# A change to a kernel

A Trainium2 kernel in raw Bass. Each change is traced through the code before it is run; then its result is given, and at the end why.

## The inputs

The reference program's inputs, by name, type and shape:

~~~text
x: float32 [64, 64, 128]
ctx_1024: float32 [64, 64, 128]
L0_xattn_Wq: float32 [64, 64]
L0_xattn_bq: float32 [64]
L0_xattn_Wk: float32 [64, 64]
L0_xattn_bk: float32 [64]
L0_xattn_Wv: float32 [64, 64]
L0_xattn_bv: float32 [64]
L0_xattn_Wo: float32 [64, 64]
L0_xattn_bo: float32 [64]
L0_ffn_Wq: float32 [128, 128]
L0_ffn_Wk: float32 [128, 128]
L0_ffn_Wv: float32 [128, 128]
L0_ffn_Wo: float32 [128, 128]
L0_ffn_Wff: float32 [128, 128]
L1_xattn_Wq: float32 [128, 128]
L1_xattn_bq: float32 [128]
L1_xattn_Wk: float32 [128, 128]
L1_xattn_bk: float32 [128]
L1_xattn_Wv: float32 [128, 128]
L1_xattn_bv: float32 [128]
L1_xattn_Wo: float32 [128, 128]
L1_xattn_bo: float32 [128]
L1_ffn_gate_w: float32 [8, 128]
L1_ffn_w1: float32 [8, 128, 352]
L1_ffn_w2: float32 [8, 352, 128]
L1_ffn_w3: float32 [8, 128, 352]
L2_xattn_Wq: float32 [128, 512]
L2_xattn_Wk: float32 [128, 512]
L2_xattn_Wv: float32 [128, 512]
L2_xattn_Wo: float32 [512, 128]
L2_xattn_bo: float32 [128]
L2_ffn_Wr: float32 [128, 8]
L2_ffn_br: float32 [8]
L2_ffn_W1: float32 [8, 128, 512]
L2_ffn_b1: float32 [8, 512]
L2_ffn_W2: float32 [8, 512, 128]
L2_ffn_b2: float32 [8, 128]
L3_xattn_Wq1: float32 [128, 128]
L3_xattn_Wk1: float32 [128, 128]
L3_xattn_Wv1: float32 [128, 128]
L3_xattn_Wq2: float32 [128, 128]
L3_xattn_Wk2: float32 [128, 128]
L3_xattn_Wv2: float32 [128, 128]
L3_xattn_fc1_w: float32 [128, 128]
L3_xattn_fc1_b: float32 [128]
L3_xattn_fc2_w: float32 [128, 128]
L3_xattn_fc2_b: float32 [128]
L3_xattn_ln1_g: float32 [128]
L3_xattn_ln1_b: float32 [128]
L3_xattn_ln2_g: float32 [128]
L3_xattn_ln2_b: float32 [128]
L3_xattn_ln3_g: float32 [128]
L3_xattn_ln3_b: float32 [128]
L3_ffn_W_r: float32 [128, 128]
L3_ffn_W_k: float32 [128, 128]
L3_ffn_W_v: float32 [128, 128]
L3_ffn_mu_r: float32 [128]
L3_ffn_mu_k: float32 [128]
~~~

## The kernel

This version passes the check below. Parts that the changes do not touch are left out, as marked.

~~~python
from contextlib import ExitStack
import numpy as np
import concourse.bass as bass
from concourse import mybir
F32 = mybir.dt.float32
BF16 = mybir.dt.bfloat16
U32 = mybir.dt.uint32
I32 = mybir.dt.int32
ALU = mybir.AluOpType
ACT = mybir.ActivationFunctionType
AX = mybir.AxisListType.X
P = 128
B, T, D = 64, 64, 128
NT = B // 2
NTOK = B * T
E = 8
# ... lines 17 to 20 left out
CHUNK = 256
# ... lines 22 to 29 left out
def pipeline(eng, n, steps, straight=False, period=2):
# ... lines 31 to 35 left out
        for lag, fn in steps:
# ... lines 37 to 47 left out
def done(eng, sem, u, per=1):
    eng.wait_ge(sem, per * u + per)
def free(eng, sem, u, bufs=2, per=1):
    if isinstance(u, int) and u < bufs:
        return
    eng.wait_ge(sem, per * u + (per - per * bufs))
def landed(eng, sems, u, p):
    eng.wait_ge(sems[p], 8 * u + (16 - 8 * p))
def pack_layout():
    cols = {}
    at = 0
    for name, n in PACK:
        cols[name] = (at, n)
        at += n
    return cols, at
PACK = [
    ("ident", 128), ("mask4", 4), ("minus12", 4), ("ones4", 128), ("maskB", 8), ("cos", 128), ("sin", 128),
    ("a0_wq", 128), ("a0_wqr", 128), ("a0_wk", 128), ("a0_wkr", 128), ("a0_wv", 128), ("a0_wo", 128),
# ... lines 66 to 72 stand in the diff
    ("a2_wq", 512), ("a2_wk", 512), ("a2_wv", 512), ("a2_wo", 512), ("a2_bo", 128),
    ("f2_wr", 8), ("f2_br", 8),
    ("a3_wq1", 128), ("a3_wk1", 128), ("a3_wv1", 128), ("a3_wq2", 128), ("a3_wk2", 128),
    ("a3_wv2", 128), ("a3_fc1", 128), ("a3_fc2", 128), ("a3_b1", 1), ("a3_b2", 128),
    ("a3_g1", 128), ("a3_c1", 128), ("a3_g2", 128), ("a3_c2", 128), ("a3_g3", 128), ("a3_c3", 128),
    ("f3_wr", 128), ("f3_wk", 128), ("f3_wv", 128), ("f3_mr", 1), ("f3_mk", 1),
]
COLS, PACKW = pack_layout()
FIRST = COLS["ones"][0]
IN_FLIGHT = 4
HEADS = 16
GH = 8
class Net:
# ... lines 86 to 88 left out
    def w(self, name, lo=0, hi=None):
        at, n = COLS[name]
        return self.W[:, at + lo:at + (n if hi is None else hi)]
def opener(net, ctx, stage):
    nc = net.nc
    net.stale, net.current = net.current, []
    def sb(name, shape, dt=F32):
        return ctx.enter_context(nc.sbuf_tensor(f"{stage}_{name}", shape, dt))
    def ps(name, shape, dt=F32):
        return ctx.enter_context(nc.psum_tensor(f"{stage}_{name}", shape, dt))
    def sem(name):
        net.current.append(ctx.enter_context(nc.semaphore(f"{stage}_{name}")))
        return net.current[-1]
    return sb, ps, sem
def clear_stale(net, sp):
    for sem in net.stale:
        sp.sem_clear(sem)
class Bank:
    def __init__(self, n, uses):
        self.n, self.uses, self.order = n, uses, list(uses)
    def take(self, pe, name, u):
        at = self.order.index(name)
        lag = self.uses[name][0]
        before = [(m, u + lag - self.uses[m][0] - (k >= at)) for k, m in enumerate(self.order)]
# ... lines 113 to 119 left out
    def reader_done(self, pe, m, u):
        _, sem, per, nth = self.uses[m]
        pe.wait_ge(sem, per * u + nth)
class LayerNorm:
    def __init__(self, net, sb, sem, xn, xn_used, ready=None):
        self.net, self.xn, self.xn_used = net, xn, xn_used
# ... lines 126 to 129 left out
        self.half = sb("ln_half", [P, 2])
        self.s_half = sem("ln_half")
# ... lines 132 to 135 left out
        self.s_xn = sem("xn")
    def setup(self, pool):
        self.net.nc.gpsimd.memset(self.half[:, 0:1], -0.5).then_inc(self.s_half, 1)
        self.net.nc.gpsimd.memset(self.half[:, 1:2], LN_EPS).then_inc(self.s_half, 1)
        pool.wait_ge(self.s_half, 2)
    def vector_stats(self, dve, u, p):
        nc = self.net.nc
        if self.ready:
            done(dve, self.ready, u)
        free(dve, self.s_moments, u)
        if not isinstance(u, int):
            self.moments_waits(dve, u - 1)
        nc.vector.bn_stats(self.stats[:, p, :], self.net.X[:, u, :]).then_inc(self.s_stats, 1)
# ... lines 149 to 152 left out
    def vector_moments(self, dve, u, p):
        if isinstance(u, int):
            self.moments_waits(dve, u)
        self.net.nc.vector.bn_aggr(self.moments[:, p, :], self.stats[:, p, :]).then_inc(self.s_moments, 1)
    def pool_rstd(self, pool, u, p):
        nc = self.net.nc
        done(pool, self.s_moments, u)
        free(pool, self.s_xn, u)
        nc.gpsimd.tensor_tensor(self.rstd[:, p, 0:1], self.moments[:, p, 1:2], self.half[:, 1:2],
                                ALU.add).then_inc(self.s_vareps, 1)
        done(pool, self.s_vareps, u)
        nc.gpsimd.tensor_tensor(self.rstd[:, p, 1:2], self.rstd[:, p, 0:1], self.half[:, 0:1],
                                ALU.pow).then_inc(self.s_rstd, 1)
    def vector_apply(self, dve, u, p):
        done(dve, self.s_moments, u)
        done(dve, self.s_rstd, u)
        free(dve, self.xn_used, u)
        self.net.nc.vector.tensor_scalar(self.xn[:, p, :], self.net.X[:, u, :], self.moments[:, p, 0:1],
                                         self.rstd[:, p, 1:2], ALU.subtract, ALU.mult
                                         ).then_inc(self.s_xn, 1)
def load_stage(net):
    nc = net.nc
    with ExitStack() as ctx:
        _, _, sem = opener(net, ctx, "load")
        s_first, s_zero = sem("weights"), sem("zero")
# ... lines 178 to 197 left out
def attention0_stage(net):
    nc, X, w = net.nc, net.X, net.w
    SCALE = 8 ** -0.5
    SG, HG, DEEP = 4, 4, 8
    with ExitStack() as ctx:
        sb, ps, sem = opener(net, ctx, "a0")
        xn = sb("xn", [P, 2, D])
# ... lines 205 to 211 left out
        V = sb("V", [P, 2, SG, 160])
        PT = sb("PT", [P, 2, SG, HG, D])
        mx = sb("mx", [P, 2, SG, HG])
# ... lines 215 to 220 left out
        rden = sb("rden", [P, D])
        zT = sb("zT", [P, 2, D])
        S = ps("S", [P, 2, 512])
# ... lines 224 to 227 left out
        pY = ps("pY", [P, 512])
# ... lines 229 to 233 left out
        s_proj, s_v, s_vs = sem("proj"), sem("v"), sem("v_out")
        s_cos, s_sin, s_rot, s_qk, s_msk = sem("cos"), sem("sin"), sem("rot"), sem("qk"), sem("masked")
        s_S, s_mx, s_split = sem("scores"), sem("max"), sem("split")
        s_mt, s_mts, s_ST, s_exp = sem("max_t"), sem("max_t_out"), sem("scores_t"), sem("exp")
        s_o, s_rd, s_zn, s_y, s_x = sem("o"), sem("rden"), sem("zn"), sem("y"), sem("x")
        ln = LayerNorm(net, sb, sem, xn, s_proj)
# ... lines 240 to 244 left out
                def fn(u, p):
                    free(sp, reader, u)
                    sp.dma_start(tile[:, p % 2, :], net.dram["ctx"][2 * u:2 * u + 2] if isinstance(u, int)
                                 else net.dram["ctx"][bass.ds(2 * u, 2)]).then_inc(sems[p % 2], 16)
# ... lines 249 to 294 left out
            nc.vector.tensor_copy(identb[:, :], w("ident")).then_inc(s_tb, 1)
# ... lines 296 to 308 left out
                def fn(u, p):
                    dve.wait_ge(s_S, 2 * u + half + 1)
                    free(dve, s_split, u, per=5)
                    nc.vector.tensor_reduce(mx[:, p % 2, 2 * half:2 * half + 2],
                                            S[:, :, :].rearrange("p g (h k) -> p g h k", k=D), AX, ALU.max
                                            ).then_inc(s_mx, 1)
# ... lines 315 to 331 left out
        def _(act):
# ... lines 333 to 337 left out
            def spread(u, p):
                done(act, s_qk, u)
                free(act, s_ST, u, bufs=DEEP, per=2)
                for j in range(HG):
                    i = nc.scalar.activation(qkM[:, p, :, j, :], qk[:, p], ACT.Copy,
                                             scale=w("mask4")[:, j:j + 1])
                i.then_inc(s_msk, 1)
            def exps(nth):
                def fn(u, p):
                    half = 1 - nth
                    act.wait_ge(s_ST, 2 * u + nth + 1)
                    free(act, s_o, u)
                    nc.scalar.activation(PT[:, p % 2, 2 * half:2 * half + 2].rearrange("p g h k -> p g (h k)"),
                                         ST[:, :, :], ACT.Exp, scale=SCALE).then_inc(s_exp, 1)
                return fn
            def take_v(u, p):
                done(act, s_v, u)
                free(act, s_o, u)
                dst = V[:, p % 2].rearrange("p g (h c) -> p g h c", c=40)[:, :, :, 0:8]
# ... lines 357 to 361 left out
        def _(pe):
# ... lines 363 to 367 left out
            def project(u, p):
# ... lines 369 to 375 left out
                nc.tensor.matmul(pQ[:, 3, :], w("a0_wkr"), cK[:, q, :], start=True, stop=True
                                 ).then_inc(s_proj, 1)
            def scores(half):
                def fn(u, p):
                    done(pe, s_msk, u)
                    if not (isinstance(u, int) and 2 * u + half == 0):
                        pe.wait_ge(s_mx, 2 * u + half)
                    for b in range(2):
                        r = slice(64 * half + 32 * b, 64 * half + 32 * b + 32)
                        i = nc.tensor.matmul(S[:, b, :], qk[r, p, 0, :],
                                             qkM[r, p, 1].rearrange("p h k -> p (h k)"),
                                             start=True, stop=True)
                    i.then_inc(s_S, 1)
                return fn
# ... lines 390 to 393 left out
            def scores_t(nth):
                def fn(u, p):
                    half = 1 - nth
                    if not (isinstance(u, int) and 2 * u + nth == 0):
                        pe.wait_ge(s_exp, 2 * u + nth)
                    for b in range(2):
                        at = 64 * half + 32 * b
# ... lines 401 to 405 left out
                    for j in range(HG):
                        for b in range(2):
                            at = 64 * half + 32 * b
# ... lines 409 to 413 left out
            def values(u, p):
# ... lines 415 to 417 left out
                nc.tensor.matmul(pV, cV[:, p % 2, :], w("a0_wv"), start=True, stop=True).then_inc(s_v, 1)
            def product_v(u, p):
                done(pe, s_exp, u, per=2)
                done(pe, s_vs, u)
                free(pe, s_zn, u, bufs=1)
                q = p % 2
                ones4 = w("ones4").rearrange("p (h c) -> p h c", h=HG)
                for n in range(2):
                    for j in range(HG):
                        for g in range(SG):
                            r = slice(32 * g, 32 * g + 32)
                            i = nc.tensor.matmul(pO[r, D * n:D * n + D], ones4[:, j, :] if n else V[:, q, g, 32 * j:32 * j + 32],
                                                 PT[:, q, g, j, :], start=j == 0, stop=j == HG - 1)
                i.then_inc(s_o, 1)
            def output(u, p):
                done(pe, s_zn, u)
                free(pe, s_x, u, bufs=1)
                nc.tensor.matmul(pY[:, 0:D], w("a0_wo"), zT[:, p % 2, :], start=True, stop=True
                                 ).then_inc(s_y, 1)
            pipeline(pe, NT, [(6, scores(0)), (9, scores_t(0)), (8, transpose_max), (10, product_v),
                              (6, scores(1)), (9, scores_t(1)), (11, output), (8, values), (3, project)],
                     period=DEEP)
# ... lines 440 to 469 stand in the diff
        def _(sp):
            clear_stale(net, sp)
# ... lines 472 to 618 stand in the diff
    with ExitStack() as ctx:
        sb, ps, sem = opener(net, ctx, "n0")
        sq = sb("squares", [P, PART, D])
        root = sb("root", [P, 2, NT])
        inv = sb("inv", [P, 2, NT])
        s_sq, s_ss, s_rt, s_v, s_m, s_g, s_x = [sem(n) for n in (
            "squares", "sums", "root", "factor", "scaled", "gelu", "x")]
# ... lines 626 to 632 left out
        def _(pool):
            for k in range(4):
                pool.wait_ge(s_ss, k)
                nc.gpsimd.tensor_tensor(sq[:, :, :], part(Y, k), part(Y, k), ALU.mult).then_inc(s_sq, 1)
        @block.vector
        def _(dve):
            for k in range(4):
                dve.wait_ge(s_sq, k + 1)
# ... lines 641 to 643 left out
            nc.vector.tensor_scalar(root[:, 0], root[:, 0], L2_EPS, None, ALU.max).then_inc(s_v, 1)
            dve.wait_ge(s_v, 1)
            nc.vector.reciprocal(inv[:, 0], root[:, 0]).then_inc(s_v, 1)
            dve.wait_ge(s_v, 2)
            nc.vector.tensor_tensor(root[:, 1], root[:, 1], inv[:, 0], ALU.mult).then_inc(s_v, 1)
            dve.wait_ge(s_v, 3)
            nc.vector.tensor_scalar(root[:, 1], root[:, 1], L2_EPS, None, ALU.max).then_inc(s_v, 1)
            dve.wait_ge(s_v, 4)
            nc.vector.reciprocal(inv[:, 1], root[:, 1]).then_inc(s_v, 1)
            dve.wait_ge(s_v, 5)
            nc.vector.tensor_tensor(inv[:, 0], inv[:, 0], inv[:, 1], ALU.mult).then_inc(s_v, 1)
            dve.wait_ge(s_v, 6)
            for k in range(4):
                f = inv[:, 0, PART * k:PART * k + PART].unsqueeze(2).broadcast_to([P, PART, D])
                nc.vector.tensor_tensor(part(Y, k), part(Y, k), f, ALU.mult).then_inc(s_m, 1)
            for k in range(4):
                dve.wait_ge(s_g, k + 1)
                nc.vector.tensor_tensor(part(X, k), part(X, k), part(Y, k), ALU.add).then_inc(s_x, 1)
        @block.scalar
        def _(act):
            act.wait_ge(s_ss, 4)
            nc.scalar.activation(root[:, :, :], net.norms[:, :, :], ACT.Sqrt).then_inc(s_rt, 1)
            for k in range(4):
                act.wait_ge(s_m, k + 1)
                nc.scalar.activation(part(Y, k), part(Y, k), ACT.Gelu).then_inc(s_g, 1)
def attention1_stage(net):
    nc, X, w = net.nc, net.X, net.w
    SCALE = 8 ** -0.5
    with ExitStack() as ctx:
        sb, ps, sem = opener(net, ctx, "a1")
        xn = sb("xn", [P, 2, D])
        xT = sb("xT", [P, 2, P])
        cK = sb("cK", [P, 2, P])
        cV = sb("cV", [P, 2, P])
        blk = sb("blk", [P, 2, 2, P])
        spread = sb("spread", [P, 2, 2, GH, T])
        Pr = sb("Pr", [P, 2, 2, GH * T])
        mx = sb("mx", [P, 2, 2, GH])
        V = sb("V", [P, 2, 2, 8, 2, 9])
        PT = sb("PT", [P, 2, 8, P])
        zn = sb("zn", [P, 2, D])
        zT = sb("zT", [P, 2, P])
        rden = sb("rden", [P, 2, HEADS, 1])
        allow = sb("allow", [P, T], BF16)
        identb = sb("identb", [P, P], BF16)
        S = ps("S", [P, 2, 512])
        PTp = ps("PTp", [P, 2, 512])
        pXY, pA, pVZ, pO = [ps(n, [P, 512]) for n in ("pXY", "pA", "pVZ", "pO")]
        pX, pY, pV, pZ = pXY[:, 0:128], pXY[:, 128:256], pVZ[:, 0:128], pVZ[:, 128:256]
        s_ones, s_zero, s_tb = sem("ones"), sem("zero"), sem("tables")
        s_cK = [sem("cK_even"), sem("cK_odd")]
        s_cV = [sem("cV_even"), sem("cV_odd")]
        s_xt, s_xts, s_proj = sem("xt"), sem("xt_out"), sem("proj")
        s_blk, s_spread = sem("blk"), sem("spread")
        s_S, s_mx, s_sub, s_exp = sem("scores"), sem("max"), sem("sub"), sem("exp")
        s_pt, s_pts, s_v, s_vs = sem("pt"), sem("pt_out"), sem("v"), sem("v_out")
        s_o, s_rd, s_zn, s_zt, s_zts = sem("o"), sem("rden"), sem("zn"), sem("zt"), sem("zt_out")
        s_y, s_add, s_x = sem("y"), sem("added"), sem("x")
        ln = LayerNorm(net, sb, sem, xn, s_xt)
        block = ctx.enter_context(nc.Block())
        @block.sync
        def _(sp):
            clear_stale(net, sp)
            def load_for(tile, sems, reader):
                def fn(u, p):
                    free(sp, reader, u)
                    sp.dma_start(tile[:, p, :], net.dram["ctxT"][u]).then_inc(sems[p], 16)
# ... lines 711 to 723 left out
        def _(dve):
            mask = w("maskB").unsqueeze(2).broadcast_to([P, GH, T])
            nc.vector.tensor_copy(allow[:, :], w("allow1")).then_inc(s_tb, 1)
            nc.vector.tensor_copy(identb[:, :], w("ident")).then_inc(s_tb, 1)
            def take_spread(u, p):
                done(dve, s_blk, u)
                free(dve, s_S, u, per=2)
                for g in range(2):
                    src = pA[:, 384 + T * g:384 + T * g + T].unsqueeze(1).broadcast_to([P, GH, T])
                    i = nc.vector.scalar_tensor_tensor(spread[:, p, g], src, w("a1_bk")[:, g:g + 1],
                                                       mask, ALU.add, ALU.mult)
                i.then_inc(s_spread, 1)
            def softmax(g):
                def fn(u, p):
                    Sg = S[:, g, :].rearrange("p (h k) -> p h k", k=T)
                    dve.wait_ge(s_S, 2 * u + g + 1)
                    nc.vector.tensor_reduce(mx[:, p, g, :], Sg, AX, ALU.max).then_inc(s_mx, 1)
                    dve.wait_ge(s_mx, 2 * u + g + 1)
                    free(dve, s_pt, u, per=2)
                    nc.vector.tensor_tensor(Pr[:, p, g, :].rearrange("p (h k) -> p h k", k=T), Sg,
                                            mx[:, p, g, :].unsqueeze(2).broadcast_to([P, GH, T]),
                                            ALU.subtract).then_inc(s_sub, 1)
                return fn
# ... lines 747 to 772 left out
            def take_blk(u, p):
                done(act, s_proj, u)
                free(act, s_S, u, per=2)
                for b in range(2):
                    r = slice(64 * b, 64 * b + 64)
                    for g in range(2):
                        i = nc.scalar.activation(blk[r, p, g, 64 * b:64 * b + 64],
                                                 pA[r, 256 + T * g:256 + T * g + T], ACT.Identity,
                                                 bias=w("a1_bq")[r, g:g + 1])
                i.then_inc(s_blk, 1)
            def exps(g):
                def fn(u, p):
                    act.wait_ge(s_sub, 2 * u + g + 1)
                    nc.scalar.activation(Pr[:, p, g, :], Pr[:, p, g, :], ACT.Exp, scale=SCALE
                                         ).then_inc(s_exp, 1)
# ... lines 788 to 798 left out
                def fn(u, p):
                    free(act, s_o, u)
                    act.wait_ge(s_pt, 2 * u + g + 1)
                    nc.scalar.activation(PT[:, p, 4 * g:4 * g + 4].rearrange("p j q -> p (j q)"),
                                         PTp[:, g, :], ACT.Copy).then_inc(s_pts, 1)
# ... lines 804 to 817 left out
                nc.tensor.transpose(pX, xn[:, p, :], w("ident")).then_inc(s_xt, 1)
# ... lines 819 to 844 left out
                def fn(u, p):
                    pe.wait_ge(s_exp, 2 * u + g + 1)
                    if not (isinstance(u, int) and u == 0):
                        pe.wait_ge(s_pts, 2 * u + (g - 1))
                    for j in range(4):
                        i = nc.tensor.transpose(PTp[:, g, P * j:P * j + P],
                                                Pr[:, p, g, P * j:P * j + P], w("ident"))
                    i.then_inc(s_pt, 1)
# ... lines 853 to 881 left out
                nc.tensor.transpose(pZ, zn[:, p, :], w("ident")).then_inc(s_zt, 1)
# ... lines 883 to 892 left out
    SCALE = 64 ** -0.5
    with ExitStack() as ctx:
        sb, ps, sem = opener(net, ctx, "a2")
        xn = sb("xn", [P, 2, D])
        xT = sb("xT", [P, 2, P])
# ... lines 898 to 901 left out
        V = sb("V", [P, 2, 2, 4, 2, 65])
        Pr = sb("Pr", [P, 2, 512])
        PT = sb("PT", [P, 2, 4, P])
        mx = sb("mx", [P, 2, 8])
        rden = sb("rden", [P, 2, 2, 4, 1])
        zn = sb("zn", [P, 2, 512])
        zT = sb("zT", [P, 2, 4, P])
        S, pQ, pK, pV, pT, pZ = [ps(n, [P, 512]) for n in ("S", "pQ", "pK", "pV", "pT", "pZ")]
        pO = ps("pO", [P, 2, 512])
        s_ones, s_zero = sem("ones"), sem("zero")
        s_cK = [sem("cK_even"), sem("cK_odd")]
        s_cV = [sem("cV_even"), sem("cV_odd")]
        s_xt, s_xts, s_q, s_qs, s_k, s_ks = [sem(n) for n in ("xt", "xt_out", "q", "q_out", "k", "k_out")]
        s_v, s_vs, s_S, s_mx, s_sub, s_exp = [sem(n) for n in ("v", "v_out", "scores", "max", "sub", "exp")]
        s_pt, s_pts, s_o, s_rd, s_zn = [sem(n) for n in ("pt", "pt_out", "o", "rden", "zn")]
        s_zt, s_zts, s_y, s_add, s_x = [sem(n) for n in ("zt", "zt_out", "y", "bias_added", "x")]
        combine = Combine(net, net.routing, sem)
        ln = LayerNorm(net, sb, sem, xn, s_xt, combine.s_x)
# ... lines 920 to 924 left out
                def fn(u, p):
                    free(sp, reader, u)
                    sp.dma_start(tile[:, p, :], net.dram["ctxT"][u]).then_inc(sems[p], 16)
# ... lines 928 to 951 left out
            def softmax(u, p):
                Sh = S[:, :].rearrange("p (h k) -> p h k", k=T)
                done(dve, s_S, u)
                nc.vector.tensor_reduce(mx[:, p, :], Sh, AX, ALU.max).then_inc(s_mx, 1)
                done(dve, s_mx, u)
                free(dve, s_pt, u)
                nc.vector.tensor_tensor(Pr[:, p, :].rearrange("p (h k) -> p h k", k=T), Sh,
                                        mx[:, p, :].unsqueeze(2).broadcast_to([P, 8, T]),
                                        ALU.subtract).then_inc(s_sub, 1)
# ... lines 961 to 1020 left out
                nc.tensor.transpose(pQ[:, 0:128], xn[:, p, :], w("ident")).then_inc(s_xt, 1)
# ... lines 1022 to 1044 left out
            def scores(u, p):
                done(pe, s_qs, u)
                done(pe, s_ks, u)
                free(pe, s_sub, u, bufs=1)
                for b in range(2):
                    r = slice(64 * b, 64 * b + 64)
                    for j in range(4):
                        i = nc.tensor.matmul(S[r, P * j:P * j + P], q[:, p, j, r], k[:, p, j, :, r],
                                             start=True, stop=True)
                i.then_inc(s_S, 1)
# ... lines 1055 to 1058 left out
                    i = nc.tensor.transpose(pT[:, P * j:P * j + P], Pr[:, p, P * j:P * j + P], w("ident"))
# ... lines 1060 to 1075 left out
                    i = nc.tensor.transpose(pZ[:, P * j:P * j + P], zn[:, p, P * j:P * j + P], w("ident"))
# ... lines 1077 to 1090 left out
    def __init__(self, net, sb, sem, name, used=None):
        self.net, self.used = net, used
# ... lines 1093 to 1095 left out
        self.half = sb(name + "_half", [P, 2])
        self.spare = sb(name + "_spare", [1, 1])
        self.s_half, self.s_stats, self.s_spare = sem(name + "_half"), sem(name + "_stats"), sem(name + "_sp")
# ... lines 1099 to 1115 left out
    def pool_rstd(self, pool, u, p):
        nc = self.net.nc
        done(pool, self.s_moments, u)
        nc.gpsimd.tensor_tensor(self.rstd[:, p, :, 0:1], self.moments[:, p, :, 1:2],
                                self.half[:, 1:2].unsqueeze(1).broadcast_to([P, 2, 1]), ALU.add
                                ).then_inc(self.s_vareps, 1)
        done(pool, self.s_vareps, u)
        nc.gpsimd.tensor_tensor(self.rstd[:, p, :, 1:2], self.rstd[:, p, :, 0:1],
                                self.half[:, 0:1].unsqueeze(1).broadcast_to([P, 2, 1]), ALU.pow
                                ).then_inc(self.s_rstd, 1)
    def vector_apply(self, dve, u, p, src, dsts):
        done(dve, self.s_moments, u)
        done(dve, self.s_rstd, u)
        if self.used is not None:
            free(dve, self.used, u)
        for t in range(2):
            for dst in dsts(t):
                i = self.net.nc.vector.tensor_scalar(dst, src(t), self.moments[:, p, t, 0:1],
                                                     self.rstd[:, p, t, 1:2], ALU.subtract, ALU.mult)
        i.then_inc(self.s_out, 1)
# ... lines 1136 to 1145 left out
    nc, X, Y, R, w = net.nc, net.X, net.Y, net.R, net.w
    SCALE = 8 ** -0.5
    i2 = "2" if cross else "1"
    with ExitStack() as ctx:
        sb, ps, sem = opener(net, ctx, "c3" if cross else "s3")
        xs = sb("xs", [P, 2, 2, D])
        xT = sb("xT", [P, 2, 2 * P])
        cT = sb("cT", [P, 2, 2, P]) if cross else None
        qk = sb("qk", [P, 2, 2, 2 * P])
        V = sb("V", [P, NT, D + 1])
# ... lines 1156 to 1159 left out
        mx = sb("mx", [P, 2, 2])
        Pr = sb("Pr", [P, 2, 2, P])
        PT = sb("PT", [P, 2, 2, P])
        rden = sb("rden", [P, 2, 2, 1])
        y = sb("y", [P, 2, 2, D])
        pX, pQ, pV, pS = [ps(n, [P, 512]) for n in ("pX", "pQ", "pV", "pS")]
        pL, pT, pO = [ps(n, [P, 512]) for n in ("pL", "pT", "pO")]
        s_zero, s_ones = sem("zero"), sem("ones")
        s_xs, s_xt, s_xts, s_qk, s_qks, s_v, s_vs = [sem(n) for n in (
            "xs", "xt", "xt_out", "qk", "qk_out", "v", "v_out")]
        s_S, s_Se, s_nz, s_L, s_len, s_pad, s_e1, s_e2, s_mx, s_sub, s_exp = [sem(n) for n in (
            "scores", "scores_out", "nonzero", "first_row", "lengths", "pad", "masked", "masked2",
            "max", "sub", "exp")]
        s_pt, s_pts, s_o, s_rd, s_y, s_g, s_b = [sem(n) for n in (
            "pt", "pt_out", "o", "rden", "y", "gain", "bias")]
# ... lines 1175 to 1317 left out
                    i = nc.tensor.transpose(pX[:, P * t:P * t + P], xs[:, p, t], w("ident"))
# ... lines 1319 to 1335 left out
            def scores(u, p):
                done(pe, s_qks, u)
                free(pe, s_Se, u, bufs=1)
                for t in range(2):
                    for b in range(2):
                        c = slice(P * t + T * b, P * t + T * b + T)
                        i = nc.tensor.matmul(pS[T * b:T * b + T, T * t:T * t + T], qk[:, p, 0, c],
                                             qk[:, p, 1, c], start=True, stop=True)
                i.then_inc(s_S, 1)
# ... lines 1345 to 1353 left out
                    i = nc.tensor.transpose(pT[:, P * t:P * t + P], Pr[:, p, t], w("ident"))
                i.then_inc(s_pt, 1)
            def product_v(u, p):
                done(pe, s_pts, u)
                done(pe, s_vs, u)
                free(pe, s_y, u, bufs=1)
                for t in range(2):
                    i = nc.tensor.matmul(pO[:, (D + 1) * t:(D + 1) * (t + 1)], PT[:, p, t], tile_of(V, u, t),
                                         start=True, stop=True)
                i.then_inc(s_o, 1)
# ... lines 1364 to 1366 left out
    nc, X, Y, w = net.nc, net.X, net.Y, net.w
    xs, xT, h, y = sb("xs", [P, 2, 2, D]), sb("xT", [P, 2, 2 * P]), sb("h", [P, 2, 2 * P]), sb("y", [P, 2, 2, D])
    pX, pH, pO = ps("pX", [P, 512]), ps("pH", [P, 512]), ps("pO", [P, 512])
    s_xs, s_xt, s_xts, s_h, s_hs, s_o, s_y1, s_y, s_g, s_b, s_x = [sem(n) for n in (
        "xs", "xt", "xt_out", "h", "h_out", "o", "y1", "y", "gain", "bias", "x")]
# ... lines 1372 to 1413 left out
                i = nc.tensor.transpose(pX[:, P * t:P * t + P], xs[:, p, t], w("ident"))
# ... lines 1415 to 1432 left out
    xT = sb("xT", [P, 2, 4, T + 1])
# ... lines 1434 to 1437 left out
    pX, pR, pK, pW = [ps(n, [P, 512]) for n in ("pX", "pR", "pK", "pW")]
    s_mu, s_zero, s_xt, s_xts, s_part, s_mix, s_r, s_rs, s_k, s_k1, s_k2, s_w, s_o, s_x = [
        sem(n) for n in ("mu", "zero", "xt", "xt_out", "part", "mix", "r", "r_out", "k", "k1", "k2",
                         "w", "o", "x")]
# ... lines 1442 to 1500 left out
                i = nc.tensor.transpose(pX[:, P * t:P * t + P], xs[:, p, t], w("ident"))
# ... lines 1502 to 1526 left out
        sb, ps, sem = opener(net, ctx, "m3")
# ... lines 1528 to 1550 left out
class Routing:
    def __init__(self, net, first):
        nc, ctx = net.nc, net.ctx
        name = "r1" if first else "r2"
        def sb(n, shape, dt=F32):
            return ctx.enter_context(nc.sbuf_tensor(f"{name}_{n}", shape, dt))
# ... lines 1557 to 1565 left out
    nc, X, R, w = net.nc, net.X, net.R, net.w
    with ExitStack() as ctx:
        sb, ps, sem = opener(net, ctx, "g1" if rt.first else "g2")
        xn, xT = sb("xn", [P, 2, 2, D]), sb("xT", [P, 2, 2 * P])
        pX, pL = ps("pX", [P, 512]), ps("pL", [P, 512])
# ... lines 1571 to 1623 left out
def route_stage(net, rt):
# ... lines 1625 to 1628 left out
    with ExitStack() as ctx:
        sb, ps, sem = opener(net, ctx, "t1" if first else "t2")
        L = rt.logits
# ... lines 1632 to 1774 left out
def experts_stage(net, rt):
# ... lines 1776 to 1784 left out
    NSL = CHUNK // P
# ... lines 1786 to 1914 left out
class Combine:
# ... lines 1916 to 1945 left out
    def add(self, pool, u):
        net = self.net
        self.arrive(pool, u)
        x, rows = net.X[:, u, :], (net.Y[:, u, :], net.R[:, u, :])
# ... lines 1950 to 1982 left out
def build(nc, dram):
    with ExitStack() as ctx:
        W = ctx.enter_context(nc.sbuf_tensor("W", [P, PACKW], F32))
        X = ctx.enter_context(nc.sbuf_tensor("X", [P, NT, D], F32))
# ... lines 1987 to 1990 left out
        net.Y = ctx.enter_context(nc.sbuf_tensor("Y", [P, NT, D], F32))
        net.R = ctx.enter_context(nc.sbuf_tensor("R", [P, NT, D], F32))
        net.norms = ctx.enter_context(nc.sbuf_tensor("norms", [P, 2, NT], F32))
# ... lines 1994 to 2028 left out
def lay_out(inp):
    c = constants()
    def bd(w):
        z = np.zeros((P, P), np.float32)
# ... lines 2033 to 2035 left out
    def rows(v):
        return np.broadcast_to(v[None, :], (P, v.size))
    def col(v):
        return v.reshape(-1, 1)
    turn = np.arange(64).reshape(8, 8)[:, [2, 3, 0, 1, 4, 5, 6, 7]].reshape(-1)
    g = {k: np.asarray(v) for k, v in inp.items()}
    wq, wk = g["L0_xattn_Wq"], g["L0_xattn_Wk"]
    c["a0_wq"], c["a0_wqr"] = bd(wq.T), bd(wq[turn].T)
    c["a0_wk"], c["a0_wkr"] = bd(wk.T), bd(wk[turn].T)
    c["a0_wv"], c["a0_wo"] = bd(g["L0_xattn_Wv"].T), bd(g["L0_xattn_Wo"].T)
    b = [g["L0_xattn_bq"], g["L0_xattn_bq"][turn], g["L0_xattn_bk"], g["L0_xattn_bk"][turn],
# ... lines 2047 to 2054 stand in the diff
    for n, m in (("a1_bq", "bq"), ("a1_bk", "bk")):
        v = g["L1_xattn_" + m].reshape(2, 64).T
        c[n] = np.concatenate([v, v], 0)
    c["a1_bv"], c["a1_bo"] = col(g["L1_xattn_bv"]), rows(g["L1_xattn_bo"])
    c["f1_gate"] = g["L1_ffn_gate_w"].T
    c["a2_wq"], c["a2_wk"], c["a2_wv"] = g["L2_xattn_Wq"], g["L2_xattn_Wk"], g["L2_xattn_Wv"]
    c["a2_wo"] = g["L2_xattn_Wo"].reshape(4, P, D).transpose(1, 0, 2).reshape(P, 512)
    c["a2_bo"] = rows(g["L2_xattn_bo"])
    c["f2_wr"], c["f2_br"] = g["L2_ffn_Wr"], rows(g["L2_ffn_br"])
# ... lines 2064 to 2066 left out
    c["a3_b1"], c["a3_b2"] = col(g["L3_xattn_fc1_b"]), rows(g["L3_xattn_fc2_b"])
    for i in "123":
        c["a3_g" + i], c["a3_c" + i] = rows(g[f"L3_xattn_ln{i}_g"]), rows(g[f"L3_xattn_ln{i}_b"])
    c["f3_wr"], c["f3_wk"], c["f3_wv"] = g["L3_ffn_W_r"].T, g["L3_ffn_W_k"].T, g["L3_ffn_W_v"].T
    c["f3_mr"], c["f3_mk"] = col(g["L3_ffn_mu_r"]), col(g["L3_ffn_mu_k"])
    wpack = np.ascontiguousarray(np.concatenate([c[n] for n, _ in PACK], 1))
# ... lines 2073 to 2089 left out
def kernel(**inputs):
# ... lines 2091 to 2094 left out
    dram = {n[3:-5]: nc.dram_tensor(n, a.shape, mybir.dt.from_np(a.dtype), kind="ExternalInput").ap()
            for n, a in arrays.items()}
    dram["out"] = nc.dram_tensor("out_0_dram", (B, T, D), F32, kind="ExternalOutput").ap()
    dram["slots_in"] = nc.dram_tensor("slots_in", (2 * NTOK * TOPK, D), F32).ap()
    dram["slots_out"] = nc.dram_tensor("slots_out", (NCH1 * CHUNK, D), F32).ap()
# ... lines 2100 to 2102 left out
~~~

## The check

Each version is built for the chip and then run in the instruction-level simulator with its race detector on. The run must end, and the outputs must be finite and agree with the reference within bounds. A version can fail by a data race, a semaphore race, a deadlock, NaN or inf, wrong values, a read of memory that it has not written, or a refusal by the build. The simulator fills memory that was never written with NaN and refuses most reads of bytes that still belong to an earlier tile.

## Change 1, to the kernel above

~~~diff
--- before.py
+++ after.py
@@ -66,7 +66,7 @@
     ("a0_bias", 6),
     ("ones", 128), ("tri", 128), ("sel0", 128), ("iota64", 64), ("causal", 64), ("allow1", 64),
     ("rank8", 8), ("iota8", 8), ("chunk0", NCH1), ("spare", TOPK * NT),
-    ("f0_wq", 128), ("f0_wk", 128), ("f0_wv", 128), ("f0_woT2", 256), ("f0_wo2", 256), ("f0_wff", 128),
+    ("f0_wq", 128), ("f0_wk", 128), ("f0_wv", 128), ("f0_woT", 128), ("f0_wo", 128), ("f0_wff", 128),
     ("a1_wq", 128), ("a1_wk", 128), ("a1_wv", 128), ("a1_wo", 128), ("a1_bq", 2), ("a1_bk", 2),
     ("a1_bv", 1), ("a1_bo", 128),
     ("f1_gate", 8),
@@ -440,30 +440,33 @@
 def key_attention0_stage(net):
     nc, X, w = net.nc, net.X, net.w
     SCALE = D ** -0.5
-    RUN = P + 8
+    SG, HG, RING = 4, 4, 6
     with ExitStack() as ctx:
         sb, ps, sem = opener(net, ctx, "f0")
         xn = sb("xn", [P, 2, D])
         xT = sb("xT", [P, 2, P])
-        blk = sb("blk", [P, 2, 2, P])
-        spread = sb("spread", [P, 2, 2, GH, T])
-        Pr = sb("Pr", [P, 2, HEADS, T])
+        qkv = sb("qkv", [P, RING, 3, P])
+        spread = sb("spread", [P, 2, 2, HG, T])
+        Pr = sb("Pr", [P, 3, HEADS, T])
         mx = sb("mx", [P, 2, HEADS])
+        part2 = sb("part2", [P, 2, HEADS, 32])
+        part4 = sb("part4", [P, 2, HEADS, 16])
         sums = sb("sums", [P, 2, HEADS])
-        rden = sb("rden", [P, 2, 2, GH, 1])
-        vsp = sb("vsp", [P, 2, 2, GH * RUN])
-        zT = sb("zT", [P, 2, 2, P])
-        wow = sb("wow", [P, 2, 2 * D])
+        rden = sb("rden", [P, 2, HEADS, 1])
+        V = sb("V", [P, 2, SG, 160])
+        zT = sb("zT", [P, 2, P])
+        wow = sb("wow", [P, 2 * D])
         junk = sb("junk", [P, D])
-        vraw = net.R
-        S = ps("S", [P, 2, 1024])
-        pX, pA, pZ, pY = [ps(n, [P, 512]) for n in ("pX", "pA", "pZ", "pY")]
+        S = ps("S", [P, 2, 2, 512])
+        pA = ps("pA", [P, 512])
+        pZ = ps("pZ", [P, 2, 512])
+        pY = ps("pY", [P, 512])
         s_zero = sem("zero")
-        s_xt, s_xts, s_proj, s_v = sem("xt"), sem("xt_out"), sem("proj"), sem("v")
-        s_blk, s_spread = sem("blk"), sem("spread")
+        s_xt, s_xts, s_proj, s_qkv = sem("xt"), sem("xt_out"), sem("proj"), sem("qkv")
+        s_spread, s_half, s_quart = sem("spread"), sem("half_sums"), sem("quarter_sums")
         s_S, s_mx, s_sub, s_exp, s_sum = sem("scores"), sem("max"), sem("sub"), sem("exp"), sem("sum")
         s_rd, s_vs, s_z, s_zt, s_y = sem("rden"), sem("v_out"), sem("z"), sem("zt"), sem("y")
-        s_w, s_sq, s_wz, s_wzs = sem("w_out"), sem("squares"), sem("wowff"), sem("wowff_out")
+        s_sq, s_wz, s_wzs = sem("squares"), sem("wowff"), sem("wowff_out")
         ln = LayerNorm(net, sb, sem, xn, s_xt)
         block = ctx.enter_context(nc.Block())
         @block.sync
@@ -472,147 +475,129 @@
         @block.gpsimd
         def _(pool):
             ln.setup(pool)
-            for t in (blk, vsp, zT):
-                nc.gpsimd.memset(t[:], 0.0).then_inc(s_zero, 1)
-            pipeline(pool, NT, [(1, lambda u, p: ln.pool_rstd(pool, u, p))])
+            nc.gpsimd.memset(V[:], 0.0).then_inc(s_zero, 1)
+            mask = w("mask4").unsqueeze(2).broadcast_to([P, HG, T])
+            def spread_q(u, p):
+                done(pool, s_qkv, u)
+                free(pool, s_S, u)
+                for b in range(2):
+                    src = qkv[:, u % RING, 0, T * b:T * b + T].unsqueeze(1).broadcast_to([P, HG, T])
+                    i = nc.gpsimd.tensor_tensor(spread[:, p, b], src, mask, ALU.mult)
+                i.then_inc(s_spread, 1)
+            def add_up(u, p):
+                done(pool, s_exp, u)
+                free(pool, s_quart, u)
+                nc.gpsimd.tensor_tensor(part2[:, p], Pr[:, u % 3, :, 0:32], Pr[:, u % 3, :, 32:64], ALU.add
+                                        ).then_inc(s_half, 1)
+                done(pool, s_half, u)
+                free(pool, s_sum, u)
+                nc.gpsimd.tensor_tensor(part4[:, p], part2[:, p, :, 0:16], part2[:, p, :, 16:32], ALU.add
+                                        ).then_inc(s_quart, 1)
+            pipeline(pool, NT, [(6, add_up), (1, lambda u, p: ln.pool_rstd(pool, u, p)), (4, spread_q)],
+                     straight=True)
         @block.vector
         def _(dve):
-            mask = w("maskB").unsqueeze(2).broadcast_to([P, GH, T])
-            def take_spread(u, p):
-                done(dve, s_v, u)
-                free(dve, s_S, u, per=2)
-                for g in range(2):
-                    src = pA[:, 384 + T * g:384 + T * g + T].unsqueeze(1).broadcast_to([P, GH, T])
-                    i = nc.vector.tensor_tensor(spread[:, p, g], src, mask, ALU.mult)
-                i.then_inc(s_spread, 1)
-            def softmax(g):
-                def fn(u, p):
-                    hs = slice(GH * g, GH * g + GH)
-                    Sg = S[:, p, 512 * g:512 * g + 512].rearrange("p (h k) -> p h k", k=T)
-                    dve.wait_ge(s_S, 2 * u + g + 1)
-                    nc.vector.tensor_reduce(mx[:, p, hs], Sg, AX, ALU.max).then_inc(s_mx, 1)
-                    dve.wait_ge(s_mx, 2 * u + g + 1)
-                    free(dve, s_z, u)
-                    nc.vector.tensor_tensor(Pr[:, p, hs], Sg,
-                                            mx[:, p, hs].unsqueeze(2).broadcast_to([P, GH, T]),
-                                            ALU.subtract).then_inc(s_sub, 1)
-                return fn
+            def softmax(u, p):
+                Sg = S[:, p].rearrange("p r (h k) -> p (r h) k", k=T)
+                done(dve, s_S, u)
+                nc.vector.tensor_reduce(mx[:, p], Sg, AX, ALU.max).then_inc(s_mx, 1)
+                done(dve, s_mx, u)
+                free(dve, s_z, u, bufs=3)
+                free(dve, s_half, u, bufs=3)
+                nc.vector.tensor_tensor(Pr[:, u % 3], Sg, mx[:, p].unsqueeze(2).broadcast_to([P, HEADS, T]),
+                                        ALU.subtract).then_inc(s_sub, 1)
             def divide_v(u, p):
-                done(dve, s_exp, u)
-                nc.vector.tensor_reduce(sums[:, p, :], Pr[:, p], AX, ALU.add).then_inc(s_sum, 1)
+                done(dve, s_quart, u)
+                free(dve, s_rd, u)
+                nc.vector.tensor_reduce(sums[:, p, :], part4[:, p], AX, ALU.add).then_inc(s_sum, 1)
                 done(dve, s_sum, u)
                 free(dve, s_vs, u)
-                nc.vector.reciprocal(rden[:, p].rearrange("p g h c -> p (g h c)"), sums[:, p, :]
-                                     ).then_inc(s_rd, 1)
+                nc.vector.reciprocal(rden[:, p, :, 0], sums[:, p, :]).then_inc(s_rd, 1)
                 done(dve, s_rd, u)
                 free(dve, s_z, u)
-                for b in range(2):
-                    r = slice(64 * b, 64 * b + 64)
-                    out = vsp[r, p].rearrange("p g (h x) -> p g h x", x=RUN)[:, :, :, 64 * b:64 * b + 8]
-                    i = nc.vector.tensor_tensor(
-                        out, vraw[r, u, :].rearrange("p (g h c) -> p g h c", g=2, c=8),
-                        rden[r, p].broadcast_to([64, 2, GH, 8]), ALU.mult)
-                i.then_inc(s_vs, 1)
-            def keep_w(u, p):
-                done(dve, s_y, u)
-                nc.vector.tensor_copy(net.Y[:, u, :], pY[:, 128:256]).then_inc(s_w, 1)
-            dve.wait_ge(s_zero, 3)
+                dst = V[:, p].rearrange("p g (h c) -> p g h c", c=40)[:, :, :, 0:8]
+                nc.vector.tensor_tensor(dst, qkv[:, u % RING, 2].rearrange("p (g h c) -> p g h c", g=SG, h=HG),
+                                        rden[:, p].rearrange("p (g h) c -> p g h c", g=SG).broadcast_to([P, SG, HG, 8]),
+                                        ALU.mult).then_inc(s_vs, 1)
+            dve.wait_ge(s_zero, 1)
             dve.wait_ge(s_wz, 1)
-            nc.vector.tensor_copy(wow[:, :, D:2 * D], pA[:, 0:2 * D].rearrange("p (g d) -> p g d", g=2)
-                                  ).then_inc(s_wzs, 1)
-            nc.vector.tensor_copy(wow[:, :, 0:D], w("f0_wo2").rearrange("p (g d) -> p g d", g=2)
-                                  ).then_inc(s_wzs, 1)
-            pipeline(dve, NT, [(4, take_spread), (9, keep_w),
-                               (2, lambda u, p: ln.vector_apply(dve, u, p)),
-                               (0, lambda u, p: ln.vector_stats(dve, u, p)),
-                               (1, lambda u, p: ln.vector_moments(dve, u, p)), (6, divide_v),
-                               (5, softmax(0)), (5, softmax(1))])
+            nc.vector.tensor_copy(wow[:, D:2 * D], pA[:, 0:D]).then_inc(s_wzs, 1)
+            nc.vector.tensor_copy(wow[:, 0:D], w("f0_wo")).then_inc(s_wzs, 1)
+            pipeline(dve, NT, [(2, lambda u, p: ln.vector_apply(dve, u, p)), (5, softmax),
+                               (1, lambda u, p: ln.vector_moments(dve, u, p)),
+                               (0, lambda u, p: ln.vector_stats(dve, u, p)), (7, divide_v)], straight=True)
         @block.scalar
         def _(act):
-            act.wait_ge(s_zero, 3)
             def take_xt(u, p):
                 done(act, s_xt, u)
                 free(act, s_proj, u)
-                nc.scalar.activation(xT[:, p, :], pX[:, 0:128], ACT.Copy).then_inc(s_xts, 1)
-            def take_blk(u, p):
+                nc.scalar.activation(xT[:, p, :], pA[:, 384:512], ACT.Copy).then_inc(s_xts, 1)
+            def take_qkv(u, p):
                 done(act, s_proj, u)
-                free(act, s_S, u, per=2)
-                for b in range(2):
-                    r = slice(64 * b, 64 * b + 64)
-                    i = nc.scalar.activation(blk[r, p, :, 64 * b:64 * b + 64],
-                                             pA[r, 256:384].rearrange("p (g t) -> p g t", t=T), ACT.Copy)
-                i.then_inc(s_blk, 1)
-                nc.scalar.activation(vraw[:, u, :], pA[:, 128:256], ACT.Copy).then_inc(s_v, 1)
+                free(act, s_S, u, bufs=RING)
+                free(act, s_vs, u, bufs=RING)
+                nc.scalar.activation(qkv[:, u % RING].rearrange("p a t -> p (a t)"), pA[:, 0:384], ACT.Copy
+                                     ).then_inc(s_qkv, 1)
             def exps(u, p):
-                done(act, s_sub, u, per=2)
-                nc.scalar.activation(Pr[:, p], Pr[:, p], ACT.Exp, scale=SCALE).then_inc(s_exp, 1)
+                done(act, s_sub, u)
+                nc.scalar.activation(Pr[:, u % 3], Pr[:, u % 3], ACT.Exp, scale=SCALE).then_inc(s_exp, 1)
             def take_z(u, p):
                 done(act, s_z, u)
                 free(act, s_y, u)
-                for b in range(2):
-                    r = slice(64 * b, 64 * b + 64)
-                    i = nc.scalar.activation(zT[r, p, :, 64 * b:64 * b + 64],
-                                             pZ[r, 0:128].rearrange("p (g t) -> p g t", t=T), ACT.Copy)
-                i.then_inc(s_zt, 1)
+                nc.scalar.activation(zT[:, p].rearrange("p (b t) -> p b t", b=2), pZ[:, :, 0:T], ACT.Copy
+                                     ).then_inc(s_zt, 1)
             def squares(u, p):
-                done(act, s_w, u)
-                nc.scalar.activation(junk[:, :], pY[:, 0:128], ACT.Square,
-                                     accum_out=net.norms[:, 0, u:u + 1] if isinstance(u, int)
-                                     else net.norms[:, 0, bass.ds(u, 1)]).then_inc(s_sq, 1)
-            pipeline(act, NT, [(9, squares), (7, take_z), (3, take_blk), (5, exps), (2, take_xt)])
+                done(act, s_y, u)
+                nc.scalar.activation(junk[:, :], pY[:, 0:D], ACT.Square,
+                                     accum_out=net.norms[:, 0, u:u + 1]).then_inc(s_sq, 1)
+                nc.scalar.activation(net.Y[:, u, :], pY[:, D:2 * D], ACT.Copy).then_inc(s_sq, 1)
+            pipeline(act, NT, [(2, take_xt), (5, exps), (3, take_qkv), (8, take_z), (9, squares)],
+                     straight=True)
         @block.tensor
         def _(pe):
-            for g in range(2):
-                i = nc.tensor.matmul(pA[:, D * g:D * g + D], w("f0_woT2", D * g, D * g + D), w("f0_wff"),
-                                     start=True, stop=True)
-            i.then_inc(s_wz, 1)
+            nc.tensor.matmul(pA[:, 0:D], w("f0_woT"), w("f0_wff"), start=True, stop=True).then_inc(s_wz, 1)
             def transpose_x(u, p):
                 done(pe, ln.s_xn, u)
                 free(pe, s_xts, u, bufs=1)
-                nc.tensor.transpose(pX[:, 0:128], xn[:, p, :], w("ident")).then_inc(s_xt, 1)
+                free(pe, s_qkv, u, bufs=1)
+                nc.tensor.transpose(pA[:, 384:512], xn[:, p, :], w("ident")).then_inc(s_xt, 1)
             def project(u, p):
                 done(pe, s_xts, u)
-                free(pe, s_spread, u, bufs=1)
-                nc.tensor.matmul(pA[:, 128:256], xT[:, p, :], w("f0_wv"), start=True, stop=True)
-                for b in range(2):
-                    r = slice(64 * b, 64 * b + 64)
-                    for g in range(2):
-                        c = slice(64 * g, 64 * g + 64)
-                        nc.tensor.matmul(pA[r, 256 + T * g:256 + T * g + T], w("f0_wk")[:, c],
-                                         xT[:, p, r], start=True, stop=True)
-                        i = nc.tensor.matmul(pA[r, 384 + T * g:384 + T * g + T], w("f0_wq")[:, c],
-                                             xT[:, p, r], start=True, stop=True)
-                i.then_inc(s_proj, 1)
-            def scores(g):
-                def fn(u, p):
-                    done(pe, s_spread, u)
-                    done(pe, s_blk, u)
-                    free(pe, s_sub, u, per=2)
-                    nc.tensor.matmul(S[:, p, 512 * g:512 * g + 512], blk[:, p, g, :],
-                                     spread[:, p, g].rearrange("p h t -> p (h t)"),
-                                     start=True, stop=True).then_inc(s_S, 1)
-                return fn
-            def product_v(g):
-                def fn(u, p):
-                    if g == 0:
-                        done(pe, s_vs, u)
-                        free(pe, s_zt, u, bufs=1)
-                    for h in range(GH):
-                        i = nc.tensor.matmul(pZ[:, T * g:T * g + T], vsp[:, p, g, P * h:P * h + P],
-                                             Pr[:, p, GH * g + h, :], start=h == 0, stop=h == GH - 1)
-                    if g == 1:
-                        i.then_inc(s_z, 1)
-                return fn
+                free(pe, s_qkv, u, bufs=1)
+                nc.tensor.matmul(pA[:, 0:128], w("f0_wq"), xT[:, p, :], start=True, stop=True)
+                nc.tensor.matmul(pA[:, 128:256], w("f0_wk"), xT[:, p, :], start=True, stop=True)
+                nc.tensor.matmul(pA[:, 256:384], xT[:, p, :], w("f0_wv"), start=True, stop=True
+                                 ).then_inc(s_proj, 1)
+            def scores(u, p):
+                done(pe, s_spread, u)
+                free(pe, s_sub, u)
+                for half in range(2):
+                    for b in range(2):
+                        for r in range(2):
+                            at = 64 * r + 32 * half
+                            rows = slice(at, at + 32)
+                            i = nc.tensor.matmul(S[64 * b:64 * b + 64, p, r, 256 * half:256 * half + 256],
+                                                 qkv[rows, u % RING, 1, T * b:T * b + T],
+                                                 spread[rows, p, b].rearrange("p h t -> p (h t)"),
+                                                 start=True, stop=True)
+                i.then_inc(s_S, 1)
+            def product_v(u, p):
+                done(pe, s_vs, u)
+                free(pe, s_zt, u, bufs=1)
+                for j in range(HG):
+                    for g in range(SG):
+                        for b in range(2):
+                            rows = slice(64 * b, 64 * b + 64)
+                            i = nc.tensor.matmul(pZ[32 * g:32 * g + 32, b, 0:T], V[rows, p, g, 32 * j:32 * j + 32],
+                                                 Pr[rows, u % 3, HG * g + j, :], start=j == 0, stop=j == HG - 1)
+                i.then_inc(s_z, 1)
             def output(u, p):
                 done(pe, s_zt, u)
-                free(pe, s_sq, u, bufs=1)
-                for g in range(2):
-                    i = nc.tensor.matmul(pY[:, 0:256], zT[:, p, g, :], wow[:, g, :],
-                                         start=g == 0, stop=g == 1)
-                i.then_inc(s_y, 1)
+                free(pe, s_sq, u, bufs=1, per=2)
+                nc.tensor.matmul(pY[:, 0:256], zT[:, p, :], wow[:, :], start=True, stop=True).then_inc(s_y, 1)
             pe.wait_ge(s_wzs, 2)
-            pipeline(pe, NT, [(5, scores(0)), (5, scores(1)), (9, output), (7, product_v(0)),
-                              (7, product_v(1)), (3, project), (2, transpose_x)])
+            pipeline(pe, NT, [(5, scores), (3, project), (9, output), (2, transpose_x), (8, product_v)],
+                     straight=True)
 def norm_gelu_stage(net):
     nc, X, Y = net.nc, net.X, net.Y
     PART = NT // 4
@@ -2047,8 +2032,7 @@
          g["L0_xattn_bv"], g["L0_xattn_bo"]]
     c["a0_bias"] = np.stack([np.concatenate([v, v]) for v in b], 1)
     c["f0_wq"], c["f0_wk"], c["f0_wv"] = g["L0_ffn_Wq"], g["L0_ffn_Wk"], g["L0_ffn_Wv"]
-    groups = [np.concatenate([g["L0_ffn_Wo"][64 * n:64 * n + 64]] * 2, 0) for n in range(2)]
-    c["f0_wo2"], c["f0_woT2"] = np.concatenate(groups, 1), np.concatenate([m.T for m in groups], 1)
+    c["f0_wo"], c["f0_woT"] = g["L0_ffn_Wo"], g["L0_ffn_Wo"].T
     c["f0_wff"] = g["L0_ffn_Wff"]
     for n, m in (("a1_wq", "Wq"), ("a1_wk", "Wk"), ("a1_wv", "Wv"), ("a1_wo", "Wo")):
         c[n] = g["L1_xattn_" + m].T
~~~

### Trace

1. The diff in order.
 - PACK: `f0_woT2` and `f0_wo2` (256 columns each) become `f0_woT` and `f0_wo` (128 each).
 - Buffers: `blk`, `vsp` and the `net.R` scratch go. `qkv` (ring of 6), `part2`, `part4` and `V` come. `Pr` gets 3 slots; `spread`, `zT` and `wow` shrink.
 - PSUM: `S` [P,2,2,512], `pA`, `pZ` [P,2,512], `pY`. The transpose moves from `pX` into `pA[:, 384:512]`.
 - Semaphores: `s_qkv`, `s_half`, `s_quart` are new; `s_v`, `s_blk`, `s_w` go.
 - Pool: gains `spread_q` and `add_up`.
 - Vector: one `softmax`, new `divide_v`; `keep_w` and `take_spread` go.
 - Scalar: `take_qkv`, `take_z`, `squares`, with a new step order.
 - Tensor: `transpose_x` and `project` share `pA`; new `scores`, `product_v`, `output`.
 - `lay_out`: writes `c["f0_wo"]` and `c["f0_woT"]`.

2. Names and shapes. Does every new weight name have a writer? `c["f0_wo"], c["f0_woT"] = g["L0_ffn_Wo"], g["L0_ffn_Wo"].T` supplies both, 128 columns each. The setup matmul takes `w("f0_woT")` as stationary operand, so `pA[:, 0:D]` is Wo·Wff, 128 by 128, and `wow` holds Wo in columns 0:128 and the product in 128:256. `output` writes 256 fp32 columns, 1 KiB, inside bank `pY`. Closed.

3. Space. PSUM: `S` is 2·2·512·4 = 8 KiB = 4 banks, `pA` 1, `pZ` 2, `pY` 1, in all 8 of 8. SBUF: the main old buffers `blk`, `spread`, `Pr`, `vsp`, `zT`, `wow` are 2048+8192+8192+17408+2048+2048 = 39936 bytes. The new `qkv`, `spread`, `Pr`, `part2`, `part4`, `V`, `zT`, `wow` are 9216+4096+12288+4096+2048+5120+1024+1024 = 38912. The pack loses 1024 bytes as well. No growth.

4. Operands. Pool touches only `qkv`, `spread`, `Pr`, `part2`, `part4` and the mask, all SBUF, so the Trainium skill's PSUM page, which denies GpSimd any PSUM access, is respected. Each `scores` output is 256 columns in one bank. `V` is cleared whole before `dve.wait_ge(s_zero, 1)`. Head j is written at 40j..40j+8 and read through 32j..32j+32, so it lies at offset 8j of the window. That puts the four heads of group g in four disjoint 8-row strips, and the zeros fill the rest. Legal and written.

5. Values. `scores` for `at = 64 * r + 32 * half` covers group 2r+half and writes columns 256·half + 64h in bank r. The view `"p r (h k) -> p (r h) k"` gives head 8r+4·half+h. `product_v` reads head `HG * g + j`, so the numbering agrees. In `pZ`, the interleaved accumulation over j for the four g lies in four different quadrants, and b selects the bank. The `start` of one group therefore does not clear another's bits.

6. `Pr` reuse. Slot u%3 is rewritten by `softmax(u)` after `free(dve, s_z, u, bufs=3)` and `free(dve, s_half, u, bufs=3)`. For u = 3 these ask for `s_z >= 1` and `s_half >= 1`, so product 0 and the first half-sum 0 are complete. Both readers are covered.

7. `qkv` reuse. For u = 6, `take_qkv` asks `s_S >= 1` and `s_vs >= 1`. Scores 0 followed `s_spread >= 1`, so the Pool read of slot 0 is covered too.

8. Shared bank `pA`. Can Tensor write columns 384:512 while Scalar reads columns 0:384? The new line in `transpose_x`, `free(pe, s_qkv, u, bufs=1)`, waits for `s_qkv >= 1*u + (1-1)` = u, so `take_qkv(u-1)` must be complete. `project(u)` waits `done(pe, s_xts, u)`, so `take_xt(u)` has finished. The collision is excluded. The new wait has to be met, however, and the order of steps on Scalar decides that.

9. Step order. `for lag, fn in steps:` walks a list, and trip t runs a step of lag L on tile t-L. The passing `attention0_stage` supports list order within a trip: `scores(0)` and `scores(1)` have the same lag 6, and the waits on `s_mx` (2u+half) need the half 0 score before the half 1 score. Lines 37 to 47 are left out; nothing printed shows a reordering.
 - Scalar list: `(2, take_xt), (5, exps), (3, take_qkv), (8, take_z), (9, squares)`.
 - Tensor list: `(5, scores), (3, project), (9, output), (2, transpose_x), (8, product_v)`.

10. First trips by hand.
 - Trip 2, Tensor: `transpose_x(0)`. Both `free` calls return for u = 0; `done(ln.s_xn, 0)` is met. `s_xt` becomes 1.
 - Trip 2, Scalar: `take_xt(0)` waits `s_xt >= 1`, runs, and `s_xts` becomes 1.
 - Trip 3, Tensor: `project(0)` waits `s_xts >= 1`, runs, and `s_proj` becomes 1. Then `transpose_x(1)` waits `s_xts >= 1` (met) and `s_qkv >= 1`.
 - Trip 3, Scalar: `take_xt(1)` comes first and waits `done(act, s_xt, 1)`, that is `s_xt >= 2`. `take_qkv(0)`, the only writer of `s_qkv`, stands later in the same trip.

11. Does something else raise either semaphore? `s_xt` is incremented only by the transpose and `s_qkv` only by `take_qkv`. `take_xt(1)` needs `transpose_x(1)`, which needs `take_qkv(0)`, which is behind `take_xt(1)` on Scalar's in-order queue. The Trainium skill's TensorE page lets only LDWEIGHTS be pulled ahead, and it calls ScalarE strict FIFO, so neither engine passes its wait. The cycle is closed at `s_xt` = 1, `s_qkv` = 0.

12. Could the old order have hidden this? The old Scalar list ended with `(5, exps), (2, take_xt)` after `(3, take_blk)`, and the transpose wrote its own bank `pX` without a wait on the projection's readers. Both the order and the wait changed. At a middle trip, say 20, the same pair would be `take_xt(18)` ahead of `take_qkv(17)`, with `transpose_x(18)` asking `s_qkv >= 18`. The last trips are never reached.

13. Remaining places. In `scores`, rows 0:32 (half 0) and rows 32:64 (half 1) both write bank r at the same partitions, from different row tiles with no wait between. The PSUM page warns that two row tiles may not access one bank at the same time, and the TensorE page describes small matmuls as concurrent. Three other matmuls stand between such a pair, so overlap is possible and not proved. This lies at trip 5, after the stall at trip 3. Pool's `add_up(t-6)` needs `exps(t-6)` from Scalar's trip t-1, and `spread_q(t-4)` needs `take_qkv(t-4)`, also from trip t-1; no second cycle appears there.

14. Weighing. The wait cycle of steps 10 and 11 is met at the second tile on every schedule and comes before any `scores` matmul. The row-tile overlap of step 13 ranks behind it. The only reservation is the omitted body of `pipeline`, should it sort its steps. The forecast is a deadlock between Scalar's `take_xt(1)` and Tensor's `transpose_x(1)`.

Verdict before the run: it deadlocks (chance of passing: 8 in 100).

### Result

The version deadlocked.

~~~text
DeadlockException: Deadlock detected!
simulate(): machine quiescent with 14 timeline(s) still parked — deadlock:
  Core 0: ACT waits for PE, PE waits for ACT.
  The program has branches, so an instruction said to be still to come may never run.
  Core 0: ACT is stuck at I-6469 (Activation, kernel.py:534): f0_xt (Sem151) is 1 and must be >= 2. PE I-6943 (Matmult, kernel.py:563) would add 1, but PE is stuck at it; 30 more instructions would add to it.
  Core 0: PE is stuck at I-6943 (Matmult, kernel.py:563): f0_qkv (Sem154) is 0 and must be >= 1
~~~

## Trying a fix

Steps 10 and 11 found it: ACT at I-6469, `take_xt(1)`, reads f0_xt 1 of 2; PE at I-6943, `transpose_x(1)`, reads f0_qkv 0 of 1. A repair must put `take_qkv` ahead of both `take_xt` and `exps`, keeping the bank-guarding wait.

~~~diff
--- before.py
+++ after.py
@@ -552,5 +552,5 @@
                                      accum_out=net.norms[:, 0, u:u + 1]).then_inc(s_sq, 1)
                 nc.scalar.activation(net.Y[:, u, :], pY[:, D:2 * D], ACT.Copy).then_inc(s_sq, 1)
-            pipeline(act, NT, [(2, take_xt), (5, exps), (3, take_qkv), (8, take_z), (9, squares)],
+            pipeline(act, NT, [(3, take_qkv), (2, take_xt), (5, exps), (8, take_z), (9, squares)],
                      straight=True)
         @block.tensor
~~~

`project(t-3)` now feeds `take_qkv(t-3)`, which releases `transpose_x(t-2)` and then `take_xt(t-2)`. With `exps(t-5)` first, a second cycle would follow: `softmax(t-5)` needs `product_v(t-8)`, queued behind that transpose. The new order avoids it, and no count or space changes. The row-tile overlap of step 13 remains as a chip hazard and, with values never yet computed, is the main doubt. Chance of passing: 88 in 100.

The patched version failed with a data race.

~~~text
PsumBankConflict: PSUM bank conflict (core 0): PE WRITE(f0_S) and the earlier PE WRITE(f0_S) both use PSUM bank 0, partitions 0-31, and nothing orders them: the earlier instruction is PE instruction #2028 and engine PE is only synchronized with PE instructions through #2026. PSUM collision: two Tensor Engine matmuls from different row tiles (stationary operands at SBUF partitions 0 and 32, tiling mode 32x64) write the same PSUM bank quadrant (partitions 0-63 and 0-63) without ordering. The PE array runs different row tiles of one tiling mode concurrently; on trn2 this is NRT error 1004 (PSUM_COLLISION) at 4 or more fp32 columns per matmul and silently wrong sums at 1-2 columns. Order the two with a semaphore wait, or put them on different banks. (neuron-cc's scheduler fences such pairs, in a pass concourse does not run; Tile serializes the accesses to each PSUM bank.)
[cut]
~~~

### A second try, on top of the first

The first fault is gone: the run reaches `scores`, where the overlap of step 13 shows; the message is cut at its end. It names two PE writes to f0_S, bank 0, partitions 0-31, from stationary operands at SBUF partitions 0 and 32, with PE synchronized only through #2026 and the earlier write at #2028. `at = 64 * r + 32 * half` gives 0 and 32 for r = 0, yet `S[64 * b:64 * b + 64, p, r, ...]` takes its bank from p and r. The change's loop over `half` set this off; r = 1 has the same slip with 64 and 96. All eight banks are taken, so a wait on completion must part the halves. `product_v` gives each row tile its own bank b, and `free(pe, s_sub, u)` parts later tiles in the same S slot.

~~~diff
--- before.py
+++ after.py
@@ -465,4 +465,5 @@
         s_xt, s_xts, s_proj, s_qkv = sem("xt"), sem("xt_out"), sem("proj"), sem("qkv")
         s_spread, s_half, s_quart = sem("spread"), sem("half_sums"), sem("quarter_sums")
+        s_first = sem("first_scores")
         s_S, s_mx, s_sub, s_exp, s_sum = sem("scores"), sem("max"), sem("sub"), sem("exp"), sem("sum")
         s_rd, s_vs, s_z, s_zt, s_y = sem("rden"), sem("v_out"), sem("z"), sem("zt"), sem("y")
@@ -573,4 +574,6 @@
                 free(pe, s_sub, u)
                 for half in range(2):
+                    if half == 1:
+                        done(pe, s_first, u)
                     for b in range(2):
                         for r in range(2):
@@ -581,4 +584,6 @@
                                                  spread[rows, p, b].rearrange("p h t -> p (h t)"),
                                                  start=True, stop=True)
+                    if half == 0:
+                        i.then_inc(s_first, 1)
                 i.then_inc(s_S, 1)
             def product_v(u, p):
~~~

The last matmul of half 0 raises `s_first` to u+1, and half 1 waits for that count. Matmuls complete in order, so all four are finished and both banks are safe. The increment stands before the wait on the same queue, so no cycle arises. The stage gains one semaphore, which `net.current` hands on for clearing. Left are the semaphore total and faults in `product_v` or the values, not yet reached. Chance of passing: 87 in 100.

The patched version passed the check.

The runs confirm that both faults are gone in the simulator; the patched version was not run on a chip. The wait cures the overlap and gives up concurrency between the halves. Two claims go too far. "A repair must": `exps` could stay ahead of `take_qkv` were `product_v` listed before `transpose_x`; that order was not run, and like the first try's argument it rests on `pipeline` keeping the list order, in lines that are left out. "so a wait on completion must part the halves": without the double buffer of `S`, four banks serve four row tiles.

## Why change 1 failed

The first rule is that an in-order queue may not hold the step that raises a semaphore to the awaited count behind one that needs that count, directly or through another engine. It comes from the code's waits and from the Trainium skill's ScalarE queue, strict FIFO. Before the change the transpose had `pX` to itself and needed no such wait. A chip would hang too, since the skill's "Debugging Trainium Hangs" page names unsatisfiable semaphore waits as a cause.

The second rule is that two matmuls from different row tiles of one tiling mode may not write one PSUM bank and quadrant unordered, even at disjoint columns. It comes from the skill's PSUM page, which measures error 1004 at 4 or more fp32 columns per matmul; these write 256. Matmuls that start and complete in program order can still overlap in time, so queue order does not part them. Before the change, `scores` read all 128 rows of `blk` and `spread`, one full-height tile, so no two row tiles met in a bank of `S`.

The trace in hindsight. The forecast was right for the first run. Steps 10 and 11 decided it. Step 13 had named the fault of the second run, as "possible and not proved"; that run confirmed it once the cycle was gone. Its "rows 0:32 (half 0) and rows 32:64 (half 1) both write bank r" holds for r = 0; r = 1 uses 64:96 and 96:128. Its search for further cycles covered only Pool and missed the one at trip 8, which the first try's forecast gives and no run tested. Step 4, "Pool touches only `qkv`, `spread`, `Pr`, `part2`, `part4` and the mask", is false: Pool also clears `V` and runs `ln.setup` and `ln.pool_rstd`, all on SBUF. Steps 9 and 14 rested on the left-out body of `pipeline`; the first result settles that doubt for this pair.

To carry over. When two producers are moved into one PSUM bank and a new wait guards it, walk one trip of each in-order engine and check that the reader which raises the awaited semaphore, where it raises the awaited count in the same trip, is listed before any step that needs the guarded write, directly or through a third engine. When small matmuls replace a full-height one, also check that each 32-partition quadrant of a bank is written from one row tile, or that a wait parts the tiles.
